# A change to a kernel

A Trainium2 kernel in Tile for eight cores. Each change is traced through the code before it is run; then its result is given, and at the end why.

## The reference

~~~python
import numpy as np
import jax
import jax.numpy as jnp
def _softmax(x, axis=-1):
    return jax.nn.softmax(x, axis=axis)
def _gelu(x):
    return jax.nn.gelu(x, approximate=True)
def _silu(x):
    return jax.nn.silu(x)
def _sigmoid(x):
    return jax.nn.sigmoid(x)
def _layernorm(x, axis=-1, eps=1e-05):
    m = jnp.mean(x, axis=axis, keepdims=True)
    v = jnp.var(x, axis=axis, keepdims=True)
    return (x - m) / jnp.sqrt(v + eps)
def _scatter_add(tgt, idx, src, axis=0):
    return tgt.at[idx].add(src)
def _segment_sum(src, seg, n):
    return jax.ops.segment_sum(src, seg, n)
kernel_name = 'mk_seq_postln_d1_jaxref_r4_a902ff'
def setup_float32(seed: int=0):
    np.random.seed(seed)
    _w = jnp.asarray
    def _L0_attn_setup():
        import jax, jax.numpy as jnp
        import numpy as np
        DIM = 256
        N_HEADS = 16
        HEAD_DIM = DIM // N_HEADS
        SCALE = HEAD_DIM ** (-0.5)
        key = jax.random.key(0)
        k1, k2, k3 = jax.random.split(key, 3)
        x = jax.random.normal(k1, (4, 512, DIM), dtype=jnp.float32)
        w_qkv = jax.random.normal(k2, (DIM, 3 * DIM), dtype=jnp.float32) * DIM ** (-0.5)
        w_proj = jax.random.normal(k3, (DIM, DIM), dtype=jnp.float32) * DIM ** (-0.5)
        b_proj = jnp.zeros((DIM,), dtype=jnp.float32)
        return {'x': x, 'w_qkv': w_qkv, 'w_proj': w_proj, 'b_proj': b_proj}
    _L0_attn_in = _L0_attn_setup()
    def _L0_ffn_setup():
        import jax, jax.numpy as jnp
        import numpy as np
        B, C, D = (2, 512, 256)
        I = 512
        E, K = (8, 2)
        CF = 1.25
        key = jax.random.key(0)
        k1, k2, k3, k4 = jax.random.split(key, 4)
        scale = 0.02
        return {'hidden_states': jax.random.normal(k1, (B, C, D), jnp.float32), 'Wg': jax.random.normal(k2, (E, D), jnp.float32) * scale, 'W1': jax.random.normal(k3, (E, D, 2 * I), jnp.float32) * scale, 'W2': jax.random.normal(k4, (E, I, D), jnp.float32) * scale}
    _L0_ffn_in = _L0_ffn_setup()
    _d = {'L0_attn_x': _L0_attn_in['x'], 'L0_attn_w_qkv': _L0_attn_in['w_qkv'], 'L0_attn_w_proj': _L0_attn_in['w_proj'], 'L0_attn_b_proj': _L0_attn_in['b_proj'], 'L0_ffn_Wg': _L0_ffn_in['Wg'], 'L0_ffn_W1': _L0_ffn_in['W1'], 'L0_ffn_W2': _L0_ffn_in['W2']}
    _x0 = _d['L0_attn_x']
    _d['L0_attn_x'] = jax.random.normal(jax.random.fold_in(jax.random.key(0), 1), (32, 512, 256), dtype=_x0.dtype)
    del _x0
    return _d
def reference_float32(L0_attn_x, L0_attn_w_qkv, L0_attn_w_proj, L0_attn_b_proj, L0_ffn_Wg, L0_ffn_W1, L0_ffn_W2):
    def _L0_attn_ref(x, w_qkv, w_proj, b_proj):
        import jax, jax.numpy as jnp
        import numpy as np
        DIM = 256
        N_HEADS = 16
        HEAD_DIM = DIM // N_HEADS
        SCALE = HEAD_DIM ** (-0.5)
        b, s, d = x.shape
        qkv = (x @ w_qkv).reshape(b, s, 3, N_HEADS, HEAD_DIM)
        q, k, v = jnp.moveaxis(qkv, 2, 0)
        scores = jnp.einsum('bqhd,bkhd->bhqk', q, k) * SCALE
        attn = jax.nn.softmax(scores, axis=-1)
        out = jnp.einsum('bhqk,bkhd->bqhd', attn, v).reshape(b, s, d)
        return out @ w_proj + b_proj
    def _L0_ffn_ref(hidden_states, Wg, W1, W2):
        import jax, jax.numpy as jnp
        import numpy as np
        B, C, D = (2, 512, 256)
        I = 512
        E, K = (8, 2)
        CF = 1.25
        Bx, Cx, d = hidden_states.shape
        N = Bx * Cx
        cap = int(N * K * CF / E)
        x = hidden_states.reshape(N, d)
        logits = x @ Wg.T
        top_v, top_i = jax.lax.top_k(logits, K)
        gates = jax.nn.softmax(top_v, axis=-1)
        flat_e = top_i.reshape(N * K)
        gates_f = gates.reshape(N * K)
        tok = jnp.repeat(jnp.arange(N), K)
        onehot = jax.nn.one_hot(flat_e, E, dtype=jnp.int32)
        pos = jnp.cumsum(onehot, axis=0) - 1
        pos_f = jnp.take_along_axis(pos, flat_e[:, None], axis=1)[:, 0]
        keep = pos_f < cap
        pos_safe = jnp.where(keep, pos_f, cap)
        exp_batches = jnp.zeros((E, cap, d), x.dtype).at[flat_e, pos_safe].set(x[tok], mode='drop')
        h = jnp.einsum('ecd,edf->ecf', exp_batches, W1)
        inp, gate = jnp.split(h, 2, axis=-1)
        h = jax.nn.gelu(inp, approximate=False) * gate
        exp_out = jnp.einsum('eci,eid->ecd', h, W2)
        gathered = exp_out[flat_e, jnp.minimum(pos_safe, cap - 1)]
        contrib = jnp.where(keep, gates_f, 0.0)[:, None] * gathered
        out = jax.ops.segment_sum(contrib, tok, num_segments=N)
        return out.reshape(Bx, Cx, d)
    x = L0_attn_x
    x = _layernorm(x + _L0_attn_ref(x, L0_attn_w_qkv, L0_attn_w_proj, L0_attn_b_proj), axis=-1)
    x = _layernorm(x + _L0_ffn_ref(x, L0_ffn_Wg, L0_ffn_W1, L0_ffn_W2), axis=-1)
    return x
_drawn_inputs = setup_float32
def setup_float32(seed=0):
    import zlib
    import numpy as np
    out = dict(_drawn_inputs(seed))
    spreads = {'L0_attn_b_proj': (0.0, 0.1)}
    factors = {'L0_ffn_Wg': 3.652, 'L0_ffn_W1': 3.188, 'L0_ffn_W2': 3.181}
    for name, (base, spread) in spreads.items():
        noise = np.random.default_rng([zlib.crc32(name.encode()), seed]).standard_normal(out[name].shape)
        drawn = base * np.exp(spread * noise) if base else spread * noise
        out[name] = jnp.asarray(drawn.astype(out[name].dtype))
    for name, factor in factors.items():
        out[name] = (out[name] * factor).astype(out[name].dtype)
    return out
def setup_inputs():
    return {k: jnp.asarray(v).astype(jnp.bfloat16) for k, v in setup_float32(0).items()}
def reference(**inputs):
    out = reference_float32(**{k: v.astype(jnp.float32) for k, v in inputs.items()})
    return jax.tree.map(lambda v: v.astype(jnp.bfloat16), out)
~~~

## The kernel

This version passes the check below.

~~~python
from concourse import mybir, bass
from concourse.bass import IndirectOffsetOnAxis
from concourse.ap import dram_disjoint_views
BF = mybir.dt.bfloat16
F32 = mybir.dt.float32
I32 = mybir.dt.int32
U32 = mybir.dt.uint32
AF = mybir.ActivationFunctionType
ALU = mybir.AluOpType
AX = mybir.AxisListType
ET = mybir.EngineType
EPS = 1e-5
NB = 4
NT = 16
NU = 2
UB = NB // NU
UT = NT // NU
R = 512 * UB
NJ = 2 * UT + 7
CAP = 5120
DEN_LO = 1e-24
DEN_HI = 1e33
HP = 400
NOSYNC = mybir.DependencyInfo(mybir.DependencyClass.NoSync, mybir.DependencyReason.DATA)
WHY = "the value is clamped or a count where it is made"
def input_shard_spec():
    return {"L0_attn_x": (("core_a", "core_b", "hbm"), None, None)}
def kernel(tc, ins, outs):
    nc = tc.nc
    x_d = ins["L0_attn_x"]
    wqkv_d = ins["L0_attn_w_qkv"]
    wp_d = ins["L0_attn_w_proj"]
    bp_d = ins["L0_attn_b_proj"]
    wg_d = ins["L0_ffn_Wg"]
    w1_d = ins["L0_ffn_W1"]
    w2_d = ins["L0_ffn_W2"]
    out = outs[0]
    from contextlib import ExitStack
    st = ExitStack()
    cp = st.enter_context(tc.sbuf_pool(name="const", bufs=1))
    ps = st.enter_context(tc.tile_pool(name="ps", bufs=1, space=bass.MemoryType.PSUM))
    dr = st.enter_context(tc.tile_pool(name="dr", bufs=1, space=bass.MemoryType.DRAM))
    def pm(shape, dt=F32):
        return ps.tile(shape, dt, tag="m", bufs=3, name="m")
    V, G, S, P = nc.vector, nc.gpsimd, nc.scalar, nc.tensor
    x_sb = [cp.tile([128, 4, 256], BF, name=f"x_sb{b}") for b in range(NB)]
    def load_x(b):
        nc.sync.dma_start(out=x_sb[b][:], in_=x_d[b].rearrange("(t p) d -> p t d", p=128))
    load_x(0)
    wq_raw = cp.tile([128, 2, 768], BF, name="wq_raw")
    nc.scalar.dma_start(out=wq_raw[:], in_=wqkv_d.rearrange("(c p) f -> p c f", p=128))
    for b in range(1, NB):
        load_x(b)
    wp_pad = cp.tile([128, 4, 264], BF, name="wp_pad")
    G.memset(wp_pad[:], 0.0)
    wp_v = wp_d.rearrange("(m q a p r) d -> p q r m a d", m=2, q=2, a=2, p=2)
    wg_raw = cp.tile([8, 256], BF, name="wg_raw")
    brow = cp.tile([1, 264], BF, name="brow")
    bT = cp.tile([128, 2], BF, name="bT")
    for j in range(4):
        for m in range(2):
            nc.scalar.dma_start(out=wp_pad[32 * j:32 * j + 16, 2 * m:2 * m + 2, 0:256], in_=wp_v[j // 2][j % 2][:, m])
    nc.scalar.dma_start(out=wg_raw[:], in_=wg_d[:, :])
    nc.scalar.dma_start(out=brow[:, 0:256], in_=bp_d[:].unsqueeze(0))
    nc.scalar.dma_start(out=bT[:], in_=bp_d.rearrange("(c p) -> p c", p=128))
    ident = cp.tile([128, 128], BF, name="ident")
    G.memset(ident[:], 0.0)
    G.affine_select(out=ident[:], in_=ident[:], compare_op=ALU.not_equal, fill=1.0, base=0,
                    pattern=[[-1, 128]], channel_multiplier=1)
    hrow = cp.tile([128, 4], F32, name="hrow")
    for a in range(4):
        V.tensor_reduce(hrow[:, a:a + 1], ident[:].rearrange("p (j a r) -> p j a r", a=4, r=16)[:, :, a, :],
                        axis=AX.XY, op=ALU.add)
    v_aug = [cp.tile([128, 4, 16, 32], BF, name=f"v_aug{b}") for b in range(2)]
    for b in range(2):
        G.memset(v_aug[b][:], 1.0)
    upper = cp.tile([128, 128], BF, name="upper")
    G.memset(upper[:], 0.0)
    G.affine_select(out=upper[:], in_=upper[:], compare_op=ALU.is_ge, fill=1.0, base=0,
                    pattern=[[-1, 128]], channel_multiplier=1)
    ones = cp.tile([128, 128], BF, name="ones")
    V.memset(ones[:], 1.0)
    it = cp.tile([128, 8], I32, name="it")
    G.iota(it[:], pattern=[[-1, 8]], base=8, channel_multiplier=0)
    w8 = cp.tile([128, 8], F32, name="w8")
    V.tensor_copy(w8[:], it[:])
    er = cp.tile([128, 8], F32, name="er")
    V.tensor_scalar(er[:], w8[:], -float(R), 8.0 * R, op0=ALU.mult, op1=ALU.add)
    itj = cp.tile([1, NJ], I32, name="itj")
    G.iota(itj[:], pattern=[[1, NJ]], base=0, channel_multiplier=0)
    jt = cp.tile([1, NJ], F32, name="jt")
    V.tensor_copy(jt[:], itj[:])
    itr = cp.tile([128, 8, 8], I32, name="itr")
    G.iota(itr[:], pattern=[[1, 8], [-1, 8]], base=0, channel_multiplier=0)
    tri = cp.tile([128, 8, 8], F32, name="tri")
    V.tensor_scalar(tri[:], itr[:], 0.0, None, op0=ALU.is_gt)
    negh = cp.tile([128, NT], F32, name="negh")
    V.memset(negh[:], -0.5)
    reset = cp.tile([128, 8, 4], F32, name="reset")
    V.memset(reset[:], 1.0)
    V.memset(reset[:, :, 0:1], 0.0)
    zero8 = cp.tile([128, 8], F32, name="zero8")
    V.memset(zero8[:], 0.0)
    zero = cp.tile([128, 256], BF, name="zero")
    V.memset(zero[:], 0.0)
    x1 = cp.tile([128, NT, 256], BF, name="x1")
    mv = cp.tile([128, NT, 2], F32, name="mv")
    rstd = cp.tile([128, NT], F32, name="rstd")
    lraw = cp.tile([128, NT, 8], F32, name="lraw")
    den = cp.tile([128, 16, 16], F32, name="den")
    oh = [cp.tile([128, NT, 8], F32, name=f"oh{k}") for k in range(2)]
    pos = cp.tile([128, NT, 8], F32, name="pos")
    gt = [cp.tile([128, NT], F32, name=f"gt{k}") for k in range(2)]
    cnt = [cp.tile([128, 8], F32, name=f"cnt{b}") for b in range(NB)]
    tb = [cp.tile([128, 8], F32, name=f"tb{u}") for u in range(NU)]
    wreg = [cp.tile([1, NJ], I32, name=f"wreg{u}") for u in range(NU)]
    rreg = [cp.tile([1, NJ], I32, name=f"rreg{u}") for u in range(NU)]
    hs = cp.tile([128, NJ, 2, 512], BF, name="hs")
    wall = cp.tile([128, 8, 3072], BF, name="wall")
    wallf = wall[:].rearrange("p e f -> p (e f)")
    xs_d = [dr.tile([8 * R, 256], BF, name=f"xs_d{u}") for u in range(NU)]
    ys_d = [dr.tile([NJ * 128, 256], BF, name=f"ys_d{u}") for u in range(NU)]
    yviews = [dram_disjoint_views(ys_d[u], NJ) for u in range(NU)]
    iw = cp.tile([128, 2, 264], BF, name="iw")
    swg = cp.tile([128, 8], F32, name="swg")
    def setup_proj():
        G.memset(iw[:], 0.0)
        for c in range(2):
            V.tensor_copy(iw[:, c, 128 * c:128 * c + 128], ident[:])
            t = pm([128, 8], BF)
            P.transpose(t[:], wg_raw[:, 128 * c:128 * c + 128], ident[0:8, 0:8])
            V.tensor_copy(iw[:, c, 256:264], t[:])
        for g in range(4):
            t = pm([128, 2, 128], BF)
            for c in range(2):
                P.transpose(t[:, c, :], wp_pad[:, g, 128 * c:128 * c + 128], ident[:])
            wpT = ap.tile([128, 2, 128], BF, name="wpT", bufs=2)
            V.tensor_copy(wpT[:], t[:])
            t2 = pm([128, 8])
            for c in range(2):
                P.matmul(t2[:], lhsT=wpT[:, c, :], rhs=iw[:, c, 256:264], start=c == 0, stop=c == 1)
            V.tensor_copy(wp_pad[:, g, 256:264], t2[:])
        t = pm([1, 8])
        for c in range(2):
            P.matmul(t[:], lhsT=bT[:, c:c + 1], rhs=iw[:, c, 256:264], start=c == 0, stop=c == 1)
        V.tensor_copy(brow[:, 256:264], t[:])
        t = pm([128, 8])
        for c in range(2):
            P.matmul(t[:], lhsT=ones[:], rhs=iw[:, c, 256:264], start=c == 0, stop=c == 1)
        V.tensor_copy(swg[:], t[:])
    def load_expert(e):
        nc.sync.dma_start(out=wall[:, e, 0:2048].rearrange("p (c f) -> p c f", c=2),
                          in_=w1_d[e].rearrange("(c p) f -> p c f", p=128))
        nc.sync.dma_start(out=wall[:, e, 2048:3072].rearrange("p (c d) -> p c d", c=4),
                          in_=w2_d[e].rearrange("(c p) d -> p c d", p=128))
    def clear_xs(u, e):
        nc.sync.dma_start(out=xs_d[u][R * e:R * e + R, :].rearrange("(t p) d -> p t d", p=128),
                          in_=zero[:].unsqueeze(1).to_broadcast([128, R // 128, 256]))
    T = {}
    def prep_items(b, guard=False):
        def xt():
            xT = ap.tile([128, 2, 512], BF, name="xT", bufs=3)
            T["xT", b] = xT
            for c in range(2):
                t = pm([128, 512], BF)
                for k in range(4):
                    P.transpose(t[:, 128 * k:128 * k + 128], x_sb[b][:, k, 128 * c:128 * c + 128], ident[:])
                V.tensor_copy(xT[:, c, :], t[:])
        def v(k):
            xT = T["xT", b]
            t = pm([128, 2, 256])
            for s in range(2):
                for c in range(2):
                    P.matmul(t[:, s, :], lhsT=xT[:, c, 128 * (k + s):128 * (k + s) + 128], rhs=wq_raw[:, c, 512:768],
                             start=c == 0, stop=c == 1)
            V.tensor_copy(v_aug[b % 2][:, k:k + 2, :, 0:16], t[:].rearrange("p s (h r) -> p s h r", r=16))
        def q(m):
            if m == 0:
                T["q", b] = ap.tile([128, 2, 512], BF, name="q", bufs=2)
            t = pm([128, 512])
            for c in range(2):
                P.matmul(t[:], lhsT=wq_raw[:, c, 128 * m:128 * m + 128], rhs=T["xT", b][:, c, :], start=c == 0, stop=c == 1)
            V.tensor_copy(T["q", b][:, m, :], t[:])
        def k(m):
            if m == 0:
                T["k", b] = ap.tile([128, 8, 512], BF, name="k", bufs=2)
            t = pm([128, 512])
            for c in range(2):
                P.matmul(t[:], lhsT=wq_raw[:, c, 256 + 128 * m:384 + 128 * m], rhs=T["xT", b][:, c, :], start=c == 0, stop=c == 1)
            kf = ap.tile([128, 512], BF, name="kf", bufs=2)
            V.tensor_copy(kf[:], t[:])
            for a in range(4):
                V.tensor_scalar(T["k", b][:, 4 * m + a, :], kf[:], hrow[:, a:a + 1], None, op0=ALU.mult)
        vs = [lambda: v(0), lambda: v(2)]
        if guard:
            return [xt] + vs + [lambda: prep_guard(b)]
        return [xt, lambda: q(0), lambda: k(0), lambda: v(0), lambda: v(2), lambda: q(1), lambda: k(1)]
    def prep_guard(b):
        xT = T["xT", b]
        indcol = ap.tile([128, 1], F32, name="indcol")
        V.tensor_reduce(indcol[:], ident[:].rearrange("p (j r) -> p j r", r=32)[:, :, 16], axis=AX.X, op=ALU.add)
        pads = []
        for i in range(2):
            dst = ap.tile([128, 8, 512], BF, name="k", bufs=2)
            for g in range(4):
                m, a = g // 2, g % 2
                w = ap.tile([128, 2, 4, 32], BF, name="wpad", bufs=1)
                V.memset(w[:], 0.0)
                for c in range(2):
                    for j in range(4):
                        h = 256 * i + 128 * m + 64 * (j % 2) + 32 * a + 16 * (j // 2)
                        V.tensor_copy(w[:, c, j, 0:16], wq_raw[:, c, h:h + 16])
                t = pm([128, 512])
                for c in range(2):
                    P.matmul(t[:], lhsT=w[:, c].rearrange("p j r -> p (j r)"), rhs=xT[:, c, :], start=c == 0, stop=c == 1)
                if i == 0:
                    V.tensor_copy(dst[:, g, :], t[:])
                else:
                    V.tensor_scalar(dst[:, g, :], t[:], indcol[:], None, op0=ALU.add)
            pads.append(dst)
        qT, kT = pads
        for qt in range(4):
            mx = ap.tile([128, 16], F32, name="mx", bufs=1)
            for h in range(16):
                g, j = h // 4, h % 4
                t = pm([128, 512])
                P.matmul(t[:], lhsT=qT[32 * j:32 * j + 32, g, 128 * qt:128 * qt + 128],
                         rhs=kT[32 * j:32 * j + 32, g, :], start=True, stop=True)
                V.tensor_reduce(mx[:, h:h + 1], t[:], axis=AX.X, op=ALU.max)
            mm = ap.tile([128, 16, 32], BF, name="mm", bufs=1)
            V.memset(mm[:], 0.0)
            V.tensor_scalar(mm[:, :, 16], mx[:], -1.0, None, op0=ALU.mult)
            t = pm([128, 4, 128], BF)
            for g in range(4):
                P.transpose(t[:, g, :], mm[:, 4 * g:4 * g + 4, :].rearrange("p j r -> p (j r)"), ident[:])
            V.tensor_tensor(qT[:, 0:4, 128 * qt:128 * qt + 128], qT[:, 0:4, 128 * qt:128 * qt + 128], t[:], op=ALU.add)
        T["q", b], T["k", b] = qT, kT
    def attention(b, fillers, guard=False):
        pend, fi = None, 0
        def av_step(g, kc, es, behind=None):
            if kc == 0:
                T["av"] = ps.tile([128, 512], F32, tag="av", bufs=1, name="av")
            av = T["av"]
            for j in range(4):
                i = P.matmul(av[32 * j:32 * j + 32, :], lhsT=v_aug[b % 2][:, kc, 8 * (g // 2) + 4 * (j % 2) + 2 * (g % 2) + j // 2, :],
                         rhs=es[j // 2][:, j % 2, :], start=kc == 0, stop=kc == 3)
                if behind is not None:
                    tc.add_manual_dep(i.ins, behind.ins.name, NOSYNC, reason="the four heads run side by side")
            if kc == 3:
                a = ap.tile([128, 512], F32, name="avs", bufs=4)
                V.tensor_copy(a[:], av[:])
                normalise(b, g, a)
        def normalise(b, g, a):
            dd = dr.tile([4, 512], F32, name="dd", bufs=3)
            nc.sync.dma_start(out=dd[:, :], in_=a[16:128:32, :])
            dn = den[:, 4 * b + g, :]
            nc.sync.dma_start(out=dn, in_=dd.rearrange("h (a f) -> (h a) f", f=16))
            rec = ap.tile([128, 16], F32, name="rec", bufs=3)
            V.reciprocal(rec[:], dn)
            rd = dr.tile([4, 512], F32, name="rd", bufs=3)
            nc.sync.dma_start(out=rd.rearrange("h (a f) -> (h a) f", f=16), in_=rec[:])
            rb = ap.tile([128, 512], F32, name="rb", bufs=3)
            for j in range(4):
                nc.sync.dma_start(out=rb[32 * j:32 * j + 32, :], in_=rd[j:j + 1, :].to_broadcast([32, 512]))
            oT = ap.tile([128, 512], BF, name="oT", bufs=6)
            G.tensor_tensor(oT[:], a[:], rb[:], op=ALU.mult)
            T["oT", b, g] = oT
        steps = [(g, kc) for g in range(4) for kc in range(4)]
        for s, (g, kc) in enumerate(steps):
            with tc.high_priority(offset=HP):
                es = []
                for pr in range(2):
                    sc = ps.tile([128, 2, 512], F32, tag="sc", bufs=2, name="sc")
                    for jj in range(2):
                        if guard:
                            rows, gq, gk = slice(32 * (2 * pr + jj), 32 * (2 * pr + jj) + 32), g, g
                        else:
                            rows, gq, gk = slice(64 * jj, 64 * jj + 64), g // 2, 2 * g + pr
                        qk = P.matmul(sc[:, jj, :], lhsT=T["k", b][rows, gk, 128 * kc:128 * kc + 128],
                                 rhs=T["q", b][rows, gq, :], start=True, stop=True)
                    e = ap.tile([128, 2, 512], BF, name="e", bufs=6)
                    S.activation(e[:], sc[:], AF.Exp, scale=0.25)
                    es.append(e)
                if pend:
                    av_step(*pend, behind=qk)
                pend = (g, kc, es)
            while fi * 16 < len(fillers) * (s + 1):
                fillers[fi]()
                fi += 1
        with tc.high_priority(offset=HP):
            av_step(*pend)
    def tail_items(b):
        def proj(k):
            n = 4 * b + k
            xT = T["xT", b]
            y = pm([128, 264])
            P.matmul(y[:], lhsT=ones[0:1, :], rhs=brow[:], start=True, stop=False)
            for c in range(2):
                P.matmul(y[:], lhsT=xT[:, c, 128 * k:128 * k + 128], rhs=iw[:, c, :], start=False, stop=False)
            for g in range(4):
                P.matmul(y[:], lhsT=T["oT", b, g][:, 128 * k:128 * k + 128], rhs=wp_pad[:, g, :], start=False, stop=g == 3)
            bn = ap.tile([128, 6], F32, name="bn", bufs=4)
            V.bn_stats(bn[:], y[:, 0:256])
            V.bn_aggr(mv[:, n, :], bn[:])
            ve = ap.tile([128, 1], F32, name="ve", bufs=4)
            V.tensor_scalar(ve[:], mv[:, n, 1:2], EPS, None, op0=ALU.add)
            G.tensor_tensor(rstd[:, n:n + 1], ve[:], negh[:, 0:1], op=ALU.pow)
            V.tensor_copy(lraw[:, n, :], y[:, 256:264])
            V.tensor_scalar(x1[:, n, :], y[:, 0:256], mv[:, n, 0:1], rstd[:, n:n + 1], op0=ALU.subtract, op1=ALU.mult)
        return [lambda k=k: proj(k) for k in range(4)]
    def bc(a, n=4):
        return a.unsqueeze(2).to_broadcast([128, n, 8])
    def bce(a, n=4):
        return a.unsqueeze(1).to_broadcast([128, n, 8])
    def t8(name, n=4):
        return rp.tile([128, n, 8], F32, name=name, bufs=1)
    def tn(name, n=4):
        return rp.tile([128, n], F32, name=name, bufs=1)
    def route(b, tag):
        with tc.high_priority(offset=HP):
            route_(b, tag)
    def route_(b, tag):
        u, sl = b // UB, slice(4 * b, 4 * b + 4)
        lg = t8("lg")
        V.tensor_tensor(lg[:], bc(mv[:, sl, 0]), bce(swg[:]), op=ALU.mult)
        V.tensor_tensor(lg[:], lraw[:, sl, :], lg[:], op=ALU.subtract)
        V.tensor_tensor(lg[:], lg[:], bc(rstd[:, sl]), op=ALU.mult)
        top = []
        src = lg
        for k in range(2):
            m = tn(f"m{k}")
            V.tensor_reduce(m[:], src[:], axis=AX.X, op=ALU.max)
            eq = t8(f"eq{k}")
            V.tensor_tensor(eq[:], src[:], bc(m[:]), op=ALU.is_equal)
            V.tensor_tensor(eq[:], eq[:], bce(w8[:]), op=ALU.mult)
            c = tn(f"c{k}")
            V.tensor_reduce(c[:], eq[:], axis=AX.X, op=ALU.max)
            V.tensor_tensor(oh[k][:, sl, :], bce(w8[:]), bc(c[:]), op=ALU.is_equal)
            top.append(m)
            if k == 0:
                l2 = t8("l2")
                V.scalar_tensor_tensor(l2[:], oh[0][:, sl, :], -1e30, lg[:], op0=ALU.mult, op1=ALU.add)
                src = l2
        sel = rp.tile([128, 4, 8], BF, name="sel", bufs=1)
        V.tensor_tensor(sel[:], oh[0][:, sl, :], oh[1][:, sl, :], op=ALU.add)
        pre = pm([128, 2, 4, 8])
        P.matmul(pre[:, 0].rearrange("p t e -> p (t e)"), lhsT=upper[:], rhs=sel[:].rearrange("p t e -> p (t e)"), start=True, stop=True)
        P.matmul(pre[:, 1].rearrange("p t e -> p (t e)"), lhsT=ones[:], rhs=sel[:].rearrange("p t e -> p (t e)"), start=True, stop=True)
        totc = rp.tile([128, 8, 4], F32, name="totc", bufs=1)
        V.tensor_copy(totc[:], pre[:, 1].rearrange("p t e -> p e t"))
        cum = rp.tile([128, 8, 4], F32, name="cum", bufs=1)
        V.tensor_tensor_scan(cum[:].rearrange("p e t -> p (e t)"), reset[:].rearrange("p e t -> p (e t)"),
                             totc[:].rearrange("p e t -> p (e t)"), 0.0, op0=ALU.mult, op1=ALU.add)
        carry = zero8 if b % UB == 0 else cnt[b - 1]
        ps_ = pos[:, sl, :]
        V.tensor_tensor(ps_, cum[:].rearrange("p e t -> p t e"), totc[:].rearrange("p e t -> p t e"), op=ALU.subtract)
        V.tensor_tensor(ps_, ps_, pre[:, 0], op=ALU.add)
        V.tensor_tensor(ps_, ps_, bce(carry[:]), op=ALU.add)
        V.tensor_tensor(cnt[b][:], carry[:], cum[:, :, 3], op=ALU.add)
        slotf = t8("slotf")
        V.tensor_tensor(slotf[:], ps_, bce(er[:]), op=ALU.add)
        slots = []
        for k in range(2):
            w = t8(f"w{k}")
            V.tensor_tensor(w[:], slotf[:], oh[k][:, sl, :], op=ALU.mult)
            sf = tn(f"sf{k}")
            V.tensor_reduce(sf[:], w[:], axis=AX.X, op=ALU.add)
            si = rp.tile([128, 4], U32, name=f"si{k}", bufs=2)
            V.tensor_copy(si[:], sf[:])
            slots.append(si)
        for n in range(4):
            for k in range(2):
                i = G.indirect_dma_start(out=xs_d[u][:, :], out_offset=IndirectOffsetOnAxis(ap=slots[k][:, n:n + 1], axis=0),
                                         in_=x1[:, 4 * b + n, :], in_offset=None)
                key = f"scatter{u}{tag}"
                tc.declare_no_dep(i.ins, group=key, reason="every assignment has a slot of its own")
                tc.add_to_no_dep_group(key, i.ins)
        d = tn("d")
        V.tensor_tensor(d[:], top[1][:], top[0][:], op=ALU.subtract)
        th = tn("th")
        S.activation(th[:], d[:], AF.Tanh, scale=-0.5)
        V.tensor_scalar(gt[0][:, sl], th[:], 0.5, 0.5, op0=ALU.mult, op1=ALU.add)
        V.tensor_scalar(gt[1][:, sl], th[:], -0.5, 0.5, op0=ALU.mult, op1=ALU.add)
    def table(u):
        c = cnt[u * UB + UB - 1]
        ti = rp.tile([128, 8], I32, name="ti", bufs=1)
        V.tensor_scalar(ti[:], c[:], 127.0, None, op0=ALU.add)
        V.tensor_scalar(ti[:], ti[:], 7, None, op0=ALU.arith_shift_right)
        tf = rp.tile([128, 8], F32, name="tf", bufs=1)
        V.tensor_copy(tf[:], ti[:])
        tcum = rp.tile([128, 8], F32, name="tcum", bufs=1)
        V.tensor_tensor_scan(tcum[:], ones[:, 0:8], tf[:], 0.0, op0=ALU.mult, op1=ALU.add)
        ge = rp.tile([1, NJ, 8], F32, name="ge", bufs=1)
        V.tensor_tensor(ge[:], tcum[0:1, :].unsqueeze(1).to_broadcast([1, NJ, 8]),
                        jt[:].unsqueeze(2).to_broadcast([1, NJ, 8]), op=ALU.is_le)
        ef = rp.tile([1, NJ], F32, name="ef", bufs=1)
        V.tensor_reduce(ef[:], ge[:], axis=AX.X, op=ALU.add)
        V.tensor_scalar(ef[:], ef[:], 7.0, None, op0=ALU.min)
        V.tensor_scalar(wreg[u][:], ef[:], 3072.0, None, op0=ALU.mult)
        V.tensor_tensor(ge[:], ge[:], tf[0:1, :].unsqueeze(1).to_broadcast([1, NJ, 8]), op=ALU.mult)
        bf = rp.tile([1, NJ], F32, name="bf", bufs=1)
        V.tensor_reduce(bf[:], ge[:], axis=AX.X, op=ALU.add)
        V.tensor_tensor(bf[:], jt[:], bf[:], op=ALU.subtract)
        V.tensor_scalar(bf[:], bf[:], 128.0, None, op0=ALU.mult)
        V.scalar_tensor_tensor(bf[:], ef[:], float(R), bf[:], op0=ALU.mult, op1=ALU.add)
        V.tensor_scalar(rreg[u][:], bf[:], 8.0 * R - 128.0, None, op0=ALU.min)
        V.tensor_tensor(tb[u][:], tcum[:], tf[:], op=ALU.subtract)
        V.tensor_scalar(tb[u][:], tb[u][:], 128.0, None, op0=ALU.mult)
    def regs(t, j0, eng, hi):
        n = min(8, NJ - j0)
        return nc.values_load_multi_w_load_instructions(t[0:1, j0:j0 + n], engines=[eng], min_val=0, max_val=hi,
                                                        skip_runtime_bounds_check_because=WHY)[1]
    def moe_regs(u, what):
        pe, sp = [], []
        for j0 in range(0, NJ, 8):
            pe.extend(regs(wreg[u], j0, ET.PE, 7 * 3072))
            if what == "all":
                sp.extend(regs(rreg[u], j0, ET.SP, 8 * R - 128))
        return pe, sp
    def moe1a(u, j, rg):
        with tc.high_priority(offset=60):
            xg = rp.tile([128, 256], BF, name="xg", bufs=6)
            nc.sync.dma_start(out=xg[:], in_=xs_d[u][bass.ds(rg[1][j], 128), :])
            t = pm([128, 2, 128], BF)
            for c in range(2):
                P.transpose(t[:, c, :], xg[:, 128 * c:128 * c + 128], ident[:])
            xgT = rp.tile([128, 2, 128], BF, name="xgT", bufs=4)
            V.tensor_copy(xgT[:], t[:])
        T["xgT", j] = xgT
    def moe1b(u, j, rg, direct):
        pe, xgT = rg[0], T["xgT", j]
        if direct or j >= NJ // 2:
            h = ps.tile([128, 2, 512], F32, tag="sc", bufs=2, name="h")
            hh = [h[:, 0, :], h[:, 1, :]]
        else:
            hh = [pm([128, 512])[:] for i in range(2)]
        for i in range(2):
            for c in range(2):
                P.matmul(hh[i], lhsT=xgT[:, c, :], rhs=wallf[:, bass.ds(pe[j] + (c * 1024 + i * 512), 512)],
                         start=c == 0, stop=c == 1)
        if direct:
            gl = rp.tile([128, 512], BF, name="gl", bufs=2)
            S.activation(gl[:], hh[0], AF.Gelu)
            V.tensor_tensor(hs[:, j, 0, :], gl[:], hh[1], op=ALU.mult)
        else:
            for i in range(2):
                V.tensor_copy(hs[:, j, i, :], hh[i])
    def moe1_items(u, rg, direct):
        AHEAD = 2
        def item(j):
            if j == 0:
                for i in range(AHEAD):
                    moe1a(u, i, rg())
            if j + AHEAD < NJ:
                moe1a(u, j + AHEAD, rg())
            moe1b(u, j, rg(), direct)
        return [lambda j=j: item(j) for j in range(NJ)]
    def gelus(j0, n):
        S.activation(hs[:, j0:j0 + n, 0, :], hs[:, j0:j0 + n, 0, :], AF.Gelu)
        for j in range(j0, j0 + n):
            V.tensor_tensor(hs[:, j, 0, :], hs[:, j, 0, :], hs[:, j, 1, :], op=ALU.mult)
    def moe2(u, j, rg):
        pe, _ = rg
        t = pm([128, 4, 128], BF)
        for c in range(4):
            P.transpose(t[:, c, :], hs[:, j, 0, 128 * c:128 * c + 128], ident[:])
        hT = rp.tile([128, 4, 128], BF, name="hT", bufs=2)
        V.tensor_copy(hT[:], t[:])
        y = pm([128, 256])
        for c in range(4):
            P.matmul(y[:], lhsT=hT[:, c, :], rhs=wallf[:, bass.ds(pe[j] + (2048 + c * 256), 256)], start=c == 0, stop=c == 3)
        ysb = rp.tile([128, 256], BF, name="ysb", bufs=3)
        S.copy(ysb[:], y[:])
        nc.sync.dma_start(out=yviews[u][j][128 * j:128 * j + 128, :], in_=ysb[:])
    rp = st.enter_context(tc.sbuf_pool(name="rp", bufs=1))
    with tc.sbuf_pool(name="ap", bufs=1) as ap:
        for f in prep_items(0):
            f()
        F = {b: [] for b in range(NB)}
        F[0] = [setup_proj] + prep_items(1)
        F[0] += [lambda: [load_expert(e) for e in range(8)]]
        F[0] += [lambda u=u, e=e: clear_xs(u, e) for u in range(NU) for e in range(8)]
        for b in range(1, NB):
            F[b] = tail_items(b - 1) + [lambda b=b: route(b - 1, "")]
            if b + 1 < NB:
                F[b] = F[b][:2] + prep_items(b + 1)[:3] + F[b][2:] + prep_items(b + 1)[3:]
            if b % UB == 0:
                F[b] += [lambda b=b: table(b // UB - 1)]
        rgs = {}
        def rg0():
            rgs[0] = moe_regs(0, "all")
        F[3] += [rg0] + moe1_items(0, lambda: rgs[0], False)
        for b in range(NB):
            attention(b, F[b])
        for f in tail_items(NB - 1):
            f()
        b1 = rp.tile([128, 2], F32, name="b1")
        dall = den[:].rearrange("p a f -> p (a f)")
        V.tensor_reduce(b1[:, 0:1], dall, axis=AX.X, op=ALU.max)
        V.tensor_reduce(b1[:, 1:2], dall, axis=AX.X, op=ALU.min)
        b2 = rp.tile([128, 2], F32, name="b2")
        V.tensor_scalar(b2[:, 0:1], b1[:, 0:1], DEN_HI, None, op0=ALU.is_gt)
        V.tensor_scalar(b2[:, 1:2], b1[:, 1:2], DEN_LO, None, op0=ALU.is_lt)
        bad = rp.tile([128, 1], BF, name="bad")
        V.tensor_tensor(bad[:], b2[:, 0:1], b2[:, 1:2], op=ALU.add)
        fp = pm([1, 1])
        P.matmul(fp[:], lhsT=bad[:], rhs=ones[:, 0:1], start=True, stop=True)
        fi = rp.tile([1, 1], I32, name="fi")
        V.tensor_copy(fi[:], fp[:])
        _, (flag,) = nc.values_load_multi_w_load_instructions(fi[:], min_val=0, max_val=1024, skip_runtime_bounds_check_because=WHY)
        with tc.If(flag > 0):
            for b in range(NB):
                for f in prep_items(b, True):
                    f()
                attention(b, [], True)
                for f in tail_items(b):
                    f()
                if b < NB - UB:
                    route(b, "x")
            table(0)
            rg = moe_regs(0, "all")
            for f in moe1_items(0, lambda: rg, False):
                f()
    for b in range(NB - UB, NB):
        if b == NB - 1:
            route(b, "")
    table(NU - 1)
    mp = st.enter_context(tc.sbuf_pool(name="mp", bufs=1))
    call = mp.tile([128, 8, 8], F32, name="call")
    ctot = mp.tile([128, 8], F32, name="ctot")
    V.tensor_tensor(ctot[:], cnt[UB - 1][:], cnt[NB - 1][:], op=ALU.add)
    with tc.collective(replica_groups=[list(range(8))], shared_outs=[call[:]], sems=1) as cc:
        (recv,) = cc.sems
        inc = cc.remote_dma_broadcast_einops(call[:], ctot[:], remote_sem=recv, repeat="R p f -> S p R f")
        cc.wait_inc(recv, inc, acquire=[call[:]])
    pid = V.partition_id()
    lower = mp.tile([128, 8, 8], F32, name="lower")
    V.tensor_tensor(lower[:], call[:].rearrange("p r e -> p e r"),
                    tri[:, bass.ds(pid, 1), :].to_broadcast([128, 8, 8]), op=ALU.mult)
    prev = mp.tile([128, NU, 8], F32, name="prev")
    V.tensor_reduce(prev[:, 0, :], lower[:], axis=AX.X, op=ALU.add)
    V.tensor_tensor(prev[:, 1, :], prev[:, 0, :], cnt[UB - 1][:], op=ALU.add)
    gsl = {}
    def gather_slots(u):
        sl = slice(UT * u, UT * u + UT)
        yrow = mp.tile([128, UT, 8], F32, name="yrow", bufs=1)
        V.tensor_tensor(yrow[:], pos[:, sl, :], bce(tb[u][:], UT), op=ALU.add)
        for k in range(2):
            w = mp.tile([128, UT, 8], F32, name="gw", bufs=2)
            V.tensor_tensor(w[:], yrow[:], oh[k][:, sl, :], op=ALU.mult)
            sf = mp.tile([128, UT], F32, name="gsf", bufs=2)
            V.tensor_reduce(sf[:], w[:], axis=AX.X, op=ALU.add)
            si = mp.tile([128, UT], U32, name=f"gs{k}", bufs=2)
            V.tensor_copy(si[:], sf[:])
            gsl[u, k] = si
    def gates(u):
        sl = slice(UT * u, UT * u + UT)
        kp = mp.tile([128, UT, 8], F32, name="kp", bufs=1)
        V.tensor_tensor(kp[:], pos[:, sl, :], bce(prev[:, u, :], UT), op=ALU.add)
        V.tensor_scalar(kp[:], kp[:], float(CAP), None, op0=ALU.is_lt)
        for k in range(2):
            w = mp.tile([128, UT, 8], F32, name="gw", bufs=2)
            V.tensor_tensor(w[:], kp[:], oh[k][:, sl, :], op=ALU.mult)
            sf = mp.tile([128, UT], F32, name="gsf", bufs=2)
            V.tensor_reduce(sf[:], w[:], axis=AX.X, op=ALU.add)
            V.tensor_tensor(gt[k][:, sl], gt[k][:, sl], sf[:], op=ALU.mult)
    fin = mp.tile([128, NT, 256], BF, name="fin")
    def combine(u, n0):
        n = UT * u + n0
        r = []
        for k in range(2):
            rk = mp.tile([128, 256], BF, name=f"r{k}", bufs=8)
            G.indirect_dma_start(out=rk[:], out_offset=None, in_=ys_d[u][:, :],
                                 in_offset=IndirectOffsetOnAxis(ap=gsl[u, k][:, n0:n0 + 1], axis=0))
            r.append(rk)
        z = mp.tile([128, 256], F32, name="z", bufs=4)
        V.scalar_tensor_tensor(z[:], r[0][:], gt[0][:, n:n + 1], x1[:, n, :], op0=ALU.mult, op1=ALU.add)
        V.scalar_tensor_tensor(z[:], r[1][:], gt[1][:, n:n + 1], z[:], op0=ALU.mult, op1=ALU.add)
        bn = mp.tile([128, 6], F32, name="bn2", bufs=4)
        V.bn_stats(bn[:], z[:])
        mv2 = mp.tile([128, 2], F32, name="mv2", bufs=4)
        V.bn_aggr(mv2[:], bn[:])
        rs2 = mp.tile([128, 1], F32, name="rs2", bufs=4)
        V.tensor_scalar(rs2[:], mv2[:, 1:2], EPS, None, op0=ALU.add)
        rr2 = mp.tile([128, 1], F32, name="rr2", bufs=4)
        G.tensor_tensor(rr2[:], rs2[:], negh[:, 0:1], op=ALU.pow)
        V.tensor_scalar(fin[:, n, :], z[:], mv2[:, 0:1], rr2[:], op0=ALU.subtract, op1=ALU.mult)
    W = 4
    def ship(q):
        ev = mp.tile([128, 8, W * 256], BF, name="ev", bufs=2)
        with tc.collective(replica_groups=[list(range(8))], shared_outs=[ev[:]], sems=1) as cc:
            (recv,) = cc.sems
            inc = cc.remote_dma_broadcast_einops(ev[:], fin[:, W * q:W * q + W, :].rearrange("p t d -> p (t d)"),
                                                 remote_sem=recv, repeat="R p f -> S p R f")
            cc.wait_inc(recv, inc, acquire=[ev[:]])
        for r in range(8):
            nc.sync.dma_start(out=out[4 * r + q].rearrange("(t p) d -> p t d", p=128),
                              in_=ev[:, r, :].rearrange("p (t d) -> p t d", t=W))
    rg = moe_regs(0, "pe")
    for j0 in range(0, NJ, 4):
        gelus(j0, min(4, NJ - j0))
    for j in range(NJ):
        moe2(0, j, rg)
    gather_slots(0)
    gates(0)
    rg = moe_regs(1, "all")
    LAG = 2
    m1 = moe1_items(1, lambda: rg, True)
    for j in range(NJ + LAG):
        if j < NJ:
            m1[j]()
        if j >= LAG:
            moe2(1, j - LAG, rg)
        if j >= 4 and j % 2 == 0 and (j - 4) // 2 < UT:
            combine(0, (j - 4) // 2)
    for q in range(UB):
        ship(q)
    gather_slots(1)
    gates(1)
    for q in range(UB):
        for n in range(4):
            combine(1, 4 * q + n)
        ship(UB + q)
    st.close()
~~~

## The check

Each version is built for the chip and then run in the instruction-level simulator with its race detector on. The run must end, and the outputs must be finite and agree with the reference within bounds. A version can fail by a data race, a semaphore race, a deadlock, NaN or inf, wrong values, a read of memory that it has not written, or a refusal by the build. The simulator fills memory that was never written with NaN and refuses most reads of bytes that still belong to an earlier tile. Tile gives a tile its slot at its first write; tiles of one tag take their slots in the order in which the code first writes them, while other ready work may be reordered; a deadlock over slots is found when the kernel is built.

## Change 1, to the kernel above

~~~diff
--- before.py
+++ after.py
@@ -20,7 +20,9 @@
 CAP = 5120
 DEN_LO = 1e-24
 DEN_HI = 1e33
+JA = 10
 HP = 400
+SYNC = mybir.DependencyInfo(mybir.DependencyClass.Sync, mybir.DependencyReason.DATA)
 NOSYNC = mybir.DependencyInfo(mybir.DependencyClass.NoSync, mybir.DependencyReason.DATA)
 WHY = "the value is clamped or a count where it is made"
 def input_shard_spec():
@@ -101,13 +103,11 @@
     V.memset(reset[:, :, 0:1], 0.0)
     zero8 = cp.tile([128, 8], F32, name="zero8")
     V.memset(zero8[:], 0.0)
-    zero = cp.tile([128, 256], BF, name="zero")
-    V.memset(zero[:], 0.0)
     x1 = cp.tile([128, NT, 256], BF, name="x1")
     mv = cp.tile([128, NT, 2], F32, name="mv")
     rstd = cp.tile([128, NT], F32, name="rstd")
     lraw = cp.tile([128, NT, 8], F32, name="lraw")
-    den = cp.tile([128, 16, 16], F32, name="den")
+    den = cp.tile([128, 8, 32], F32, name="den")
     oh = [cp.tile([128, NT, 8], F32, name=f"oh{k}") for k in range(2)]
     pos = cp.tile([128, NT, 8], F32, name="pos")
     gt = [cp.tile([128, NT], F32, name=f"gt{k}") for k in range(2)]
@@ -148,14 +148,14 @@
         for c in range(2):
             P.matmul(t[:], lhsT=ones[:], rhs=iw[:, c, 256:264], start=c == 0, stop=c == 1)
         V.tensor_copy(swg[:], t[:])
+    chain = []
     def load_expert(e):
-        nc.sync.dma_start(out=wall[:, e, 0:2048].rearrange("p (c f) -> p c f", c=2),
-                          in_=w1_d[e].rearrange("(c p) f -> p c f", p=128))
-        nc.sync.dma_start(out=wall[:, e, 2048:3072].rearrange("p (c d) -> p c d", c=4),
-                          in_=w2_d[e].rearrange("(c p) d -> p c d", p=128))
-    def clear_xs(u, e):
-        nc.sync.dma_start(out=xs_d[u][R * e:R * e + R, :].rearrange("(t p) d -> p t d", p=128),
-                          in_=zero[:].unsqueeze(1).to_broadcast([128, R // 128, 256]))
+        for dst, src in ((wall[:, e, 0:2048].rearrange("p (c f) -> p c f", c=2), w1_d[e].rearrange("(c p) f -> p c f", p=128)),
+                         (wall[:, e, 2048:3072].rearrange("p (c d) -> p c d", c=4), w2_d[e].rearrange("(c p) d -> p c d", p=128))):
+            i = G.dma_start(out=dst, in_=src)
+            if len(chain) >= 2:
+                tc.add_manual_dep(i.ins, chain[-2].ins.name, SYNC, reason="small transfers stay quick")
+            chain.append(i)
     T = {}
     def prep_items(b, guard=False):
         def xt():
@@ -249,21 +249,42 @@
             if kc == 3:
                 a = ap.tile([128, 512], F32, name="avs", bufs=4)
                 V.tensor_copy(a[:], av[:])
-                normalise(b, g, a)
-        def normalise(b, g, a):
-            dd = dr.tile([4, 512], F32, name="dd", bufs=3)
-            nc.sync.dma_start(out=dd[:, :], in_=a[16:128:32, :])
-            dn = den[:, 4 * b + g, :]
-            nc.sync.dma_start(out=dn, in_=dd.rearrange("h (a f) -> (h a) f", f=16))
-            rec = ap.tile([128, 16], F32, name="rec", bufs=3)
+                if b == NB - 1 and g >= 2:
+                    normalise_here(b, g, a)
+                elif g % 2 == 0:
+                    T["a"] = a
+                else:
+                    normalise(b, g - 1, [T["a"], a])
+        def normalise(b, g, aa):
+            dd = dr.tile([8, 512], F32, name="dd", bufs=3)
+            for i, a in enumerate(aa):
+                nc.sync.dma_start(out=dd[4 * i:4 * i + 4, :], in_=a[16:128:32, :])
+            dn = den[:, 2 * b + g // 2, :]
+            nc.sync.dma_start(out=dn, in_=dd.rearrange("h (a f) -> (h a) f", f=32))
+            rec = ap.tile([128, 32], F32, name="rec", bufs=3)
             V.reciprocal(rec[:], dn)
-            rd = dr.tile([4, 512], F32, name="rd", bufs=3)
-            nc.sync.dma_start(out=rd.rearrange("h (a f) -> (h a) f", f=16), in_=rec[:])
-            rb = ap.tile([128, 512], F32, name="rb", bufs=3)
+            rd = dr.tile([8, 512], F32, name="rd", bufs=3)
+            nc.sync.dma_start(out=rd.rearrange("h (a f) -> (h a) f", f=32), in_=rec[:])
+            rb = ap.tile([128, 2, 512], F32, name="rb", bufs=1)
             for j in range(4):
-                nc.sync.dma_start(out=rb[32 * j:32 * j + 32, :], in_=rd[j:j + 1, :].to_broadcast([32, 512]))
+                nc.sync.dma_start(out=rb[32 * j:32 * j + 32, :, :],
+                                  in_=rd.rearrange("(i j) q -> j i q", j=4)[j].unsqueeze(0).to_broadcast([32, 2, 512]))
+            for i, a in enumerate(aa):
+                oT = ap.tile([128, 512], BF, name="oT", bufs=6)
+                G.tensor_tensor(oT[:], a[:], rb[:, i, :], op=ALU.mult)
+                T["oT", b, g + i] = oT
+        def normalise_here(b, g, a):
+            if g == 2:
+                T["dd"] = dr.tile([8, 512], F32, name="dd", bufs=3)
+            dd = T["dd"]
+            nc.sync.dma_start(out=dd[4 * g - 8:4 * g - 4, :], in_=a[16:128:32, :])
+            if g == 3:
+                nc.sync.dma_start(out=den[:, 2 * b + 1, :], in_=dd.rearrange("h (a f) -> (h a) f", f=32))
+            rf = pm([128, 512])
+            V.stream_shuffle(rf[:], a[:], [16 + i % 16 for i in range(32)])
+            V.reciprocal(rf[:], rf[:])
             oT = ap.tile([128, 512], BF, name="oT", bufs=6)
-            G.tensor_tensor(oT[:], a[:], rb[:], op=ALU.mult)
+            V.tensor_tensor(oT[:], a[:], rf[:], op=ALU.mult)
             T["oT", b, g] = oT
         steps = [(g, kc) for g in range(4) for kc in range(4)]
         for s, (g, kc) in enumerate(steps):
@@ -429,7 +450,7 @@
         T["xgT", j] = xgT
     def moe1b(u, j, rg, direct):
         pe, xgT = rg[0], T["xgT", j]
-        if direct or j >= NJ // 2:
+        if direct or j >= JA:
             h = ps.tile([128, 2, 512], F32, tag="sc", bufs=2, name="h")
             hh = [h[:, 0, :], h[:, 1, :]]
         else:
@@ -459,19 +480,29 @@
         S.activation(hs[:, j0:j0 + n, 0, :], hs[:, j0:j0 + n, 0, :], AF.Gelu)
         for j in range(j0, j0 + n):
             V.tensor_tensor(hs[:, j, 0, :], hs[:, j, 0, :], hs[:, j, 1, :], op=ALU.mult)
-    def moe2(u, j, rg):
-        pe, _ = rg
+    def moe2a(u, j):
         t = pm([128, 4, 128], BF)
         for c in range(4):
             P.transpose(t[:, c, :], hs[:, j, 0, 128 * c:128 * c + 128], ident[:])
-        hT = rp.tile([128, 4, 128], BF, name="hT", bufs=2)
-        V.tensor_copy(hT[:], t[:])
+        hT = rp.tile([128, 4, 128], BF, name="hT", bufs=3)
+        S.copy(hT[:], t[:])
+        T["hT", j] = hT
+    def moe2b(u, j, rg):
+        pe, hT = rg[0], T["hT", j]
         y = pm([128, 256])
         for c in range(4):
             P.matmul(y[:], lhsT=hT[:, c, :], rhs=wallf[:, bass.ds(pe[j] + (2048 + c * 256), 256)], start=c == 0, stop=c == 3)
-        ysb = rp.tile([128, 256], BF, name="ysb", bufs=3)
+        ysb = rp.tile([128, 256], BF, name="ysb", bufs=4)
         S.copy(ysb[:], y[:])
         nc.sync.dma_start(out=yviews[u][j][128 * j:128 * j + 128, :], in_=ysb[:])
+    def second_half(u, rg):
+        for j0 in range(0, NJ, 4):
+            gelus(j0, min(4, NJ - j0))
+        for j in range(NJ + 1):
+            if j < NJ:
+                moe2a(u, j)
+            if j >= 1:
+                moe2b(u, j - 1, rg)
     rp = st.enter_context(tc.sbuf_pool(name="rp", bufs=1))
     with tc.sbuf_pool(name="ap", bufs=1) as ap:
         for f in prep_items(0):
@@ -479,7 +510,6 @@
         F = {b: [] for b in range(NB)}
         F[0] = [setup_proj] + prep_items(1)
         F[0] += [lambda: [load_expert(e) for e in range(8)]]
-        F[0] += [lambda u=u, e=e: clear_xs(u, e) for u in range(NU) for e in range(8)]
         for b in range(1, NB):
             F[b] = tail_items(b - 1) + [lambda b=b: route(b - 1, "")]
             if b + 1 < NB:
@@ -489,11 +519,17 @@
         rgs = {}
         def rg0():
             rgs[0] = moe_regs(0, "all")
-        F[3] += [rg0] + moe1_items(0, lambda: rgs[0], False)
+        m1a = moe1_items(0, lambda: rgs[0], False)
+        F[3] += [rg0] + m1a[:JA]
         for b in range(NB):
             attention(b, F[b])
         for f in tail_items(NB - 1):
             f()
+        route(NB - 1, "")
+        table(NU - 1)
+        for f in m1a[JA:]:
+            f()
+        second_half(0, rgs[0])
         b1 = rp.tile([128, 2], F32, name="b1")
         dall = den[:].rearrange("p a f -> p (a f)")
         V.tensor_reduce(b1[:, 0:1], dall, axis=AX.X, op=ALU.max)
@@ -515,16 +551,13 @@
                 attention(b, [], True)
                 for f in tail_items(b):
                     f()
-                if b < NB - UB:
-                    route(b, "x")
-            table(0)
+                route(b, "x")
+            for u in range(NU):
+                table(u)
             rg = moe_regs(0, "all")
             for f in moe1_items(0, lambda: rg, False):
                 f()
-    for b in range(NB - UB, NB):
-        if b == NB - 1:
-            route(b, "")
-    table(NU - 1)
+            second_half(0, rg)
     mp = st.enter_context(tc.sbuf_pool(name="mp", bufs=1))
     call = mp.tile([128, 8, 8], F32, name="call")
     ctot = mp.tile([128, 8], F32, name="ctot")
@@ -596,21 +629,17 @@
         for r in range(8):
             nc.sync.dma_start(out=out[4 * r + q].rearrange("(t p) d -> p t d", p=128),
                               in_=ev[:, r, :].rearrange("p (t d) -> p t d", t=W))
-    rg = moe_regs(0, "pe")
-    for j0 in range(0, NJ, 4):
-        gelus(j0, min(4, NJ - j0))
-    for j in range(NJ):
-        moe2(0, j, rg)
     gather_slots(0)
     gates(0)
     rg = moe_regs(1, "all")
-    LAG = 2
     m1 = moe1_items(1, lambda: rg, True)
-    for j in range(NJ + LAG):
+    for j in range(NJ + 2):
         if j < NJ:
             m1[j]()
-        if j >= LAG:
-            moe2(1, j - LAG, rg)
+        if 1 <= j <= NJ:
+            moe2a(1, j - 1)
+        if j >= 2:
+            moe2b(1, j - 2, rg)
         if j >= 4 and j % 2 == 0 and (j - 4) // 2 < UT:
             combine(0, (j - 4) // 2)
     for q in range(UB):
~~~

### Trace

1. The diff, hunk by hunk.
 - Constants: `JA = 10` and `SYNC` are added.
 - `zero` is dropped, and `den` goes from [128,16,16] to [128,8,32], the same 1024 bytes per partition.
 - `load_expert` moves to the GpSimd queue with a chain of dependencies. `clear_xs` is deleted.
 - `normalise` now takes two groups at a time. `normalise_here` is new and serves b = 3, g = 2 and 3, with `rf` in PSUM tag "m".
 - `moe1b` splits at `JA` instead of `NJ // 2` = 11.
 - `moe2` becomes `moe2a` and `moe2b`; `hT` has bufs 3, `ysb` has bufs 4, and the hT copy moves to ScalarE. `second_half` is new.
 - The sixteen `clear_xs` fillers leave F[0].
 - F[3] keeps ten expert items. Route 3, table 1, the other thirteen items and `second_half(0)` come before the flag.
 - The If body routes all four batches and runs both tables and `second_half(0, rg)`.
 - The unit 1 loop calls `moe2a` one trip late and `moe2b` two trips late.

2. `load_expert`: can the chain close a cycle? Expert 0 appends two DMAs. The third names `chain[-2]`, the first; the sixteenth names the fourteenth. The argument order matches `tc.add_manual_dep(i.ins, behind.ins.name, NOSYNC, ...)`, where the new instruction follows the named one. Every edge points backwards, so there is no cycle. Both ends are BF, so no cast is involved, and GpSimd may issue plain DMAs. `wall` is still fully written: 2048 + 1024 = 3072 elements per expert.

3. `normalise`, pair (0,1): do shapes and indices agree? `dd` is [8,512]. Rows 0–3 come from the first `a`, rows 4–7 from the second, each through `a[16:128:32]`, four partitions. `"h (a f) -> (h a) f", f=32` gives 8·16 = 128 rows of 32, which fits `den[:, 2 * b + g // 2, :]`. For b = 0, g = 0 the column is 0; for b = 3, g = 0 it is 6. `rd` returns through the same view. `"(i j) q -> j i q", j=4` at j gives rows j and 4 + j as [2,512], broadcast to 32 partitions, so `rb[:, i, :]` holds the reciprocal for group i. The order of heads agrees.

4. `normalise_here`: is every `den` column written before `b1` reduces it? For b = 3, g = 2 writes dd rows 0–3 (4·2−8 = 0), g = 3 writes rows 4–7, and then column 7 is loaded. All eight columns are written. In the shuffle, `[16 + i % 16 ...]` takes sources 16–31 of each 32-partition group. Those rows hold the denominators, because `v_aug` columns 16–31 stay 1.0. The output is fp32 in PSUM, a legal VectorE write. `V.tensor_tensor(oT[:], a[:], rf[:], ...)` has one PSUM input, so the Trainium skill's limit of one PSUM tensor input per VectorE instruction is kept.

5. Slots. `T["a"]` lives from g = 0 to g = 1, and `avs` has 4 slots. `rb` has one slot; its readers are the two GpSimd multiplies of the same call, so the next pair merely waits. `oT` has 6 slots: a batch's four plus the next batch's first pair, and the tails of batch b − 1 run early in the fillers of b. PSUM banks are 3 (m) + 1 (av) + 2·2 (sc) = 8, as before. `rf` is a short-lived "m" tile. SBUF grows by 1024 bytes for hT and 512 for ysb, while rb falls by 2048 and zero by 512.

6. `moe2a`/`moe2b` order. In `second_half`, j = 0 makes hT 0; j = 1 makes hT 1 and consumes 0; j = 23 consumes 22. Two hT tiles are live against three slots. In the unit 1 loop, trip 2 runs item 2, `moe2a(1,1)` and `moe2b(1,0)`; trip 24 runs `moe2b(1,22)`. ScalarE may read bf16 from PSUM. `hs` is rewritten by unit 1 only after its unit 0 readers in program order, which Tile tracks.

7. The reordered tail and the If body. `route(3, "")` uses `cnt[2]`, already made at b = 3. `table(1)` uses `cnt[3]`. The If body runs routes 0–3 before the tables, rewriting pos, oh and gt before `gates` multiplies them. `rgs[0]` is loaded in F[3], after table 0 in F[2], and is still valid outside the If. These orders hold.

8. The deleted clears: which writes fill `xs_d[u]` now? It is a DRAM-pool tile, `dr.tile([8 * R, 256], ...)`, with R = 512·2 = 1024, so 8192 rows. The remaining writer is `G.indirect_dma_start(out=xs_d[u][:, :], out_offset=...)`. Two batches × 4 row tiles × 2 choices × 128 partitions make 2048 assignments, each with its own row. So at most 2048 of 8192 rows per unit are written.

9. Which rows are read? `nc.sync.dma_start(out=xg[:], in_=xs_d[u][bass.ds(rg[1][j], 128), :])` runs for j = 0..22, always 128 rows: 23·128 = 2944 row reads. With counts c_e the blocks in use number the sum of ceil(c_e/128), between 16 and 23. Suppose c_0 = 250: j = 0 reads rows 0–127, all written; j = 1 reads rows 128–255, of which 250–255 have no writer. A middle block at an expert's end behaves likewise. For a j past the last block, `ef` is capped at 7, and the start lies past expert 7's last block, clamped to `8.0 * R - 128.0`.

10. Can the block reads happen to avoid unwritten rows? Only distinct in-use blocks could be full, and those hold 2048 rows in all, that is 16 blocks when every count is a multiple of 128. The other seven trips then still read past the written rows. Otherwise some block is partial. So for any routing, at least one of the 23 reads touches rows that nobody wrote. In the old code the `zero` stores covered all 8192 rows; no printed line replaces them.

11. Does the junk stay harmless? Those rows hold NaN. `P.transpose(t[:, c, :], xg[...], ident[:])` takes the data with an identity; the Trainium skill's tensor engine page writes it as `in.T @ identity`, which as arithmetic would give NaN·0 for good tokens too. If the transpose merely moves values, NaN stays in the junk tokens' columns: expert products, Gelu and `ys_d` rows become NaN there, and `combine` gathers only assigned rows, so outputs could remain finite. That escape concerns output values only. The check also names the read of unwritten memory itself, and the load of `xg` is such a read.

12. Weighing. The normalisation, slot and chain changes close. The removed clear leaves reads of unwritten `xs_d` rows on every schedule and every routing, first met in the unit 0 expert loads during the last attention batch. NaN in intermediates follows from the same place, so E is the neighbouring symptom, and a pass is possible only if the read is tolerated and the transposes carry NaN without spreading it. The forecast is a failure by a read of memory that was never written.

Verdict before the run: it reads memory that it has not written, or goes out of bounds (chance of passing: 24 in 100).

### Result

The version produced NaN or inf.

~~~text
concourse.bass_interp.WorkerFailure: Worker process crashed during simulation: 1 (exit code 1), 2 (exit code 1), 3 (exit code 1), 4 (exit code 1), 5 (exit code 1), 6 (exit code 1), 7 (exit code 1), 8 (exit code 1)
Worker 1 raised bass_rust.NonfiniteError: xs_d0_192 has 22784 nan elements, 69.53125%
(The other workers' errors are in this exception's `raised`, and on stderr.)
~~~

## Trying a fix

Steps 8 to 10 found this fault. `xs_d0_192` is `xs_d[0]`: 22784 NaN elements at 69.53125% imply a read of 32768, one [128, 256] `xg` block, with 89 of its 128 rows unwritten. Both units lost their clears.

~~~diff
--- before.py
+++ after.py
@@ -104,4 +104,6 @@
     zero8 = cp.tile([128, 8], F32, name="zero8")
     V.memset(zero8[:], 0.0)
+    zero = cp.tile([128, 256], BF, name="zero")
+    V.memset(zero[:], 0.0)
     x1 = cp.tile([128, NT, 256], BF, name="x1")
     mv = cp.tile([128, NT, 2], F32, name="mv")
@@ -157,4 +159,7 @@
                 tc.add_manual_dep(i.ins, chain[-2].ins.name, SYNC, reason="small transfers stay quick")
             chain.append(i)
+    def clear_xs(u, e):
+        nc.sync.dma_start(out=xs_d[u][R * e:R * e + R, :].rearrange("(t p) d -> p t d", p=128),
+                          in_=zero[:].unsqueeze(1).to_broadcast([128, R // 128, 256]))
     T = {}
     def prep_items(b, guard=False):
@@ -511,4 +516,5 @@
         F[0] = [setup_proj] + prep_items(1)
         F[0] += [lambda: [load_expert(e) for e in range(8)]]
+        F[0] += [lambda u=u, e=e: clear_xs(u, e) for u in range(NU) for e in range(8)]
         for b in range(1, NB):
             F[b] = tail_items(b - 1) + [lambda b=b: route(b - 1, "")]
~~~

The sixteen stores cover all 8192 rows of both `xs_d` tiles before any scatter, so every 128-row block is finite. `zero` costs 512 bytes per partition. While `ap` is open, `hT`, `ysb` and `rec` add 1728 bytes and `rb` gives back 2048, so the total stays below that of the passing kernel. The later steps, such as `normalise_here`, the early `second_half` and the larger If body, may still hide a second fault, but the trace closes them. Chance of passing: 84 in 100.

The patched version passed the check.

The run confirms that defined rows in `xs_d` clear the error; the patched version was not run on a chip. It cures the fault but gives up the change's removal of `zero` and the sixteen clears. They are back on `nc.sync`, outside `chain`. No run shows whether `flag` was positive, so the If body is not proven. The cause cites steps 8 to 10, but step 10's "for any routing" is false.

## Why change 1 failed

A block read needs all 128 of its rows defined, and a scatter defines only the rows that it names. The check's rule that never-written memory holds NaN decides the case. Before the change the zero stores covered every row, and Tile ordered them before the scatters.

On a chip only stale bytes would be there, and as far as the printed code shows they stay in junk tokens: `gather_slots` picks assigned rows alone. How a transpose carries a stale NaN was not run.

The trace in hindsight. The forecast of failure was right, and steps 8 and 9 hold on the missing clears and the partial blocks. The run reports the read by its NaN contents, before any output, so NaN, which step 12 called the neighbouring symptom, is the printed result.

Step 9 is false in "the start lies past expert 7's last block": there all eight `ge` are 1, so the start is 7168 + 128 · (j − total), beginning at expert 7's first block. The total is at least 16 and j at most 22, so j − total is at most 6 and the start at most 7936, below the clamp at 8064.

So step 10's "The other seven trips then still read past the written rows" and "for any routing", and step 12's "every routing", are false. With c_0 = c_7 = 1024, the sixteen blocks are full, and trips 16 to 22 read expert 7's written blocks 0 to 6 again.

Step 5's SBUF list leaves out `rec`, which grows by 3 · 64 = 192 bytes; the sum still falls. Step 11's doubt about transposes stays open, since the patched version has no NaN rows to show it.

To carry over. When a change deletes the clearing of a scatter buffer, compare the rows the scatter writes with the whole blocks the reader loads, including partly filled and spare blocks.
